# A change to a kernel

A Trainium2 kernel in raw Bass. Each change is traced through the code before it is run; then its result is given, and at the end why.

## The inputs

The reference program's inputs, by name, type and shape:

~~~text
L0_attn_x: float32 [4, 512, 512]
L0_attn_Wqk_w: float32 [128, 512]
L0_attn_Wqk_b: float32 [128]
L0_attn_Wv_w: float32 [64, 512]
L0_attn_Wv_b: float32 [64]
L0_attn_Wo_w: float32 [512, 64]
L0_attn_Wo_b: float32 [512]
L0_ffn_base_W: float32 [512, 512]
L0_ffn_base_b: float32 [512]
L0_ffn_router_W: float32 [15, 512]
L0_ffn_router_b: float32 [15]
L0_ffn_A: float32 [8, 16, 512]
L0_ffn_B: float32 [8, 512, 16]
L0_ffn_expert_map: int32 [15]
L0_c: float32 [4, 512]
L0_wmod: float32 [512, 3072]
L1_attn_wq: float32 [512, 512]
L1_attn_wk: float32 [512, 128]
L1_attn_wv: float32 [512, 128]
L1_attn_wo: float32 [512, 512]
L1_ffn_W: float32 [512, 512]
L1_ffn_b: float32 [512]
L1_ffn_Wq: float32 [256, 512]
L1_ffn_Wk: float32 [256, 512]
L1_ffn_A: float32 [8, 16, 512]
L1_ffn_Bm: float32 [8, 512, 16]
L1_c: float32 [4, 512]
L1_wmod: float32 [512, 3072]
~~~

## The kernel

This version passes the check below. Parts that the changes do not touch are left out, as marked.

~~~python
import concourse.bass as bass
from concourse import mybir
from contextlib import ExitStack
F32 = mybir.dt.float32
F32R = mybir.dt.float32r
BF16 = mybir.dt.bfloat16
I32 = mybir.dt.int32
ALU = mybir.AluOpType
ACT = mybir.ActivationFunctionType
AX = mybir.AxisListType
P = 128
D = 512
NB = 4
N = 512
TT = N // P
CH = D // P
EPS = 1e-5
GATE_MIN = 0.25
# ... lines 19 to 24 left out
MROW = 96
SEED = 1
MIN_R = 256
class Attn:
    def __init__(self, name, hd, kv, rep, steps, causal, scale, ones):
# ... lines 30 to 38 left out
        self.jobs = self.heads * TT
        self.groups = steps * self.nq * TT
        self.vch = kv * hd
# ... lines 42 to 45 left out
        self.kdma = 16 * 3 * (1 if rep == 1 else self.khs)
        self.qdma = 16 * 3
        self.mdma = 16 * 2
# ... lines 49 to 63 stand in the diff
XB = ["M0", "M1", "E0", "E1"]
# ... lines 65 to 79 stand in the diff
            uses[a.name][f"G{i % 2}"].append(j)
        uses[a.name]["high"] += [j for j in jobs if j[0] in "kqm"]
        for i in range(a.steps * a.jobs):
            uses[a.name][f"M{i % 2}"].append(i)
            uses[a.name][f"E{i % 2}"].append(i)
        for i in range(a.steps * a.nq):
            uses[a.name][f"V{i % 2}"].append(i)
# ... lines 87 to 94 left out
USES = job_tables()
class Sample:
    def __init__(self, turn, ahead=0):
        self.turn, self.ahead = turn, ahead
    def count(self, per, more):
        if isinstance(self.turn, int):
            return (self.turn + self.ahead) * per + more
        return self.turn * per + (self.ahead * per + more)
# ... lines 103 to 106 left out
ONCE = Sample(0)
def start(phase, bank):
    return SEED + sum(TURNS[p] * len(USES[p][bank]) for p in PHASES[:PHASES.index(phase)])
def before(phase, bank, job, smp):
    jobs = USES[phase][bank]
    base = 0 if bank == "high" else start(phase, bank)
    ahead = [j for j in jobs if str(j)[-1] == "'"]
    if not ahead:
        return smp.count(len(jobs), base + jobs.index(job))
    if isinstance(smp.turn, int) and smp.turn < 0:
        return base + ahead.index(job + "'")
    if smp.ahead:
        job += "'"
    if isinstance(smp.turn, int):
        jobs_here = [j for j in jobs if j not in ahead]
        return base + len(ahead) + smp.turn * len(jobs) + jobs_here.index(job)
    return smp.turn * len(jobs) + (base + len(ahead) + jobs.index(job))
def turn_start(phase, bank, smp):
    jobs = USES[phase][bank]
    return smp.count(len(jobs), start(phase, bank) + len([j for j in jobs if j[-1] == "'"]))
def g_bank(phase, job):
    here = USES[phase]["G0"]
    return "G0" if job in here or job + "'" in here else "G1"
def output_bank(phase, q):
    return (g_bank(phase, f"y{q}"), f"y{q}") if phase[0] == "a" else (XB[q], "y")
def build(nc, t):
    with ExitStack() as ctx:
        def sb(name, shape, dt=F32):
            return ctx.enter_context(nc.sbuf_tensor(name, shape, dt))
        def sem(name):
            return ctx.enter_context(nc.semaphore(name))
        x = sb("x", [P, NB * TT, D])
        xn = sb("xn", [P, TT, D])
        on = sb("on", [P, TT, D])
        hT = sb("hT", [P, CH, N])
        QS = sb("QS", [P, 16, N], F32R)
        KS = sb("KS", [P, 8, N], F32R)
        V = sb("V", [P, TT, 8, 32])
        PR = sb("PR", [P, 2, 4, N])
        partR = sb("partR", [P, 2, N], F32R)
        partL = sb("partL", [P, 2, N], F32R)
        kR = sb("kR", [P, N], F32R)
        kL = sb("kL", [P, N], F32R)
# ... lines 150 to 155 stand in the diff
        wbase = sb("wbase", [P, CH, D])
        war = sb("war", [P, CH, E * R + NMAP])
        wB = sb("wB", [E * R, D])
        wq1 = sb("wq1", [P, CH, D])
        wk1 = sb("wk1", [P, CH, P])
        wv1 = sb("wv1", [P, CH, P])
        wo1 = sb("wo1", [P, CH, D])
# ... lines 163 to 171 left out
        ident = sb("ident", [P, P])
# ... lines 173 to 177 left out
        cT = sb("cT", [P, 2, CH, NB])
        cE = sb("cE", [P, 2, CH, NB])
        cols = sb("cols", [P, 2, 4 * CH, NB])
# ... lines 181 to 183 left out
        rstd = sb("rstd", [P, TT])
# ... lines 185 to 191 left out
        rest = sb("rest", [P, TT, 16])
        sel = sb("sel", [P, TT, 16])
        lsum = sb("lsum", [P, TT])
# ... lines 195 to 203 stand in the diff
        qk = oT[:, 3, :].rearrange("p (a n) -> p a n", a=2)
        gates_dram = nc.dram_tensor("gates_scratch", (2, 2, NB, D), F32).ap()
        ps = {k: ctx.enter_context(nc.psum_tensor(k, [P, 512], F32)) for k in XB + ["G0", "G1"]}
        VV = ctx.enter_context(nc.psum_tensor("VV", [P, 2, 512], F32))
        ps["V0"], ps["V1"] = VV[:, 0, :], VV[:, 1, :]
        full = {k: sem(f"full_{k}") for k in BANKS if k[0] != "V"}
        read = {k: sem(f"read_{k}") for k in BANKS}
        ld = {k: sem(f"ld_{k}") for k in ("c", "x0", "x", "l0", "l0f", "l1", "l1f", "gates", "gate", "out")}
        ld_wmod = [sem(f"ld_wmod{n}") for n in range(6)]
        s_const = sem("s_const")
        s_constd = sem("s_constd")
        s_pad = sem("s_pad")
# ... lines 216 to 218 left out
        s_gate = sem("s_gate")
        s_vfill = sem("s_vfill")
        ph = {}
# ... lines 222 to 232 left out
        wmod_at = [[PR[:, 0, :, :], PR[:, 1, :, :], wq1[:, :, :], wo1[:, :, :], wbase[:, :, :], on[:, :, :]],
                   [wq1[:, :, :], wo1[:, :, :], on[:, :, :], PR[:, 0, :, :], PR[:, 1, :, :], wo1[:, :, :]]]
        def xt(smp, q, k=1):
            return x[:, bass.ds(smp.count(TT, q), k), :]
        def wait_alone(eng, s, value):
            eng.wait_ge(s, value)
            eng.sem_inc(s_apart, 1)
        @block.sync
        def _(sp):
            def chunks(w):
                return w.rearrange("(c p) n -> p c n", p=P)
            def row_to_all(dst, v, s):
                sp.dma_start(dst, v.rearrange("(a n) -> a n", a=1).to_broadcast([P, v.shape[0]])).then_inc(s, 16)
            def load_wmod(layer, n):
# ... lines 247 to 253 stand in the diff
                    .then_inc(ld["gate"], 16)
            def move(dst, src, s):
                sp.dma_start(dst.bitcast(F32), src.bitcast(F32)).then_inc(s, 16)
            def stack_maxima(a, step, smp):
                bank = g_bank(a.name, f"m{step}")
                sp.wait_ge(read[bank], before(a.name, bank, f"m{step}", smp) + 1)
                for row, part in ((MROW, mh), (MROW + a.khs, ml)):
                    move(QS[row:row + a.khs, step * a.rep:(step + 1) * a.rep, :], part[0:a.heads, :], ph[a.name]["mstack"])
            def stack_step0(step):
                for rows, part in ((0, partR), (32, partR), (64, partL)):
                    move(QS[rows:rows + 32, step, :], part[32 * step:32 * step + 32, 0, :], ph["a0"][f"qstack{step}"])
                for h in range(A0.khs * step, A0.khs * step + A0.khs):
                    for rows, part in ((0, partR), (32, partL), (64, partR)):
                        row, src = rows + A0.hd * (h % A0.khs), 64 + A0.hd * h
# ... lines 268 to 290 left out
            def stack_keys(half):
                for parity in range(A1.khs):
                    first = 4 * half + parity
                    src = 64 * half + 32 * parity
                    for rows, part in ((0, kR), (32, kL), (64, kR)):
                        row = rows + A1.hd * parity
                        move(KS[row:row + A1.hd, first:first + 3:2, :], part[src:src + 32, :], ph["a1"][f"kstack{half}"])
            def first1(nxt):
                projection_split("a1", "k", nxt)
                stack_keys(0)
# ... lines 301 to 306 stand in the diff
                stack_queries(2, nxt)
            def turn1(smp, nxt):
                stack_maxima(A1, 1, smp)
                stack_queries(3, smp)
                stack_maxima(A1, 2, smp)
                load_gate(1, 0, smp, "a1")
# ... lines 313 to 315 left out
                else:
                    for dst, src in ((wQK, "wQK1"), (wA1, "wA1")):
                        sp.dma_start(dst[:, :, :], chunks(t[src])).then_inc(ld["l1f"], 16)
# ... lines 319 to 339 left out
            sp.dma_start(wv0[:, :, :], chunks(t["wv0"])).then_inc(ld["l0"], 16)
# ... lines 341 to 347 left out
            sp.dma_start(war[:, :, :], chunks(t["war"])).then_inc(ld["l0f"], 16)
# ... lines 349 to 353 left out
            first0(Sample(-1, 1))
            sp.dma_start(wbase[:, :, :], chunks(t["wbase"])).then_inc(ld["l0f"], 16)
            for n in (0, 1):
# ... lines 357 to 363 stand in the diff
            with sp.Fori(0, 1) as b:
# ... lines 365 to 371 stand in the diff
            with sp.Fori(0, NB - 1) as b:
                load_gate(0, 1, Sample(b, 1), "f0")
            sp.wait_ge(ph["f0"]["xadd"], SEED + NB * TT)
            sp.dma_start(wbase[:, :, :], chunks(t["wW1"])).then_inc(ld["l1f"], 16)
            sp.dma_start(wB[:, :], t["wB1"]).then_inc(ld["l1f"], 16)
# ... lines 377 to 383 stand in the diff
            sp.wait_ge(ph["a1"]["xadd"], SEED + NB * TT)
            with sp.Fori(0, NB) as b:
                smp = Sample(b)
                load_gate(1, 1, smp, "f1")
                wait_alone(sp, ph["f1"]["xadd"], smp.count(TT, SEED + TT))
                sp.dma_start(t["out"][bass.ds(b, 1), :, :].rearrange("a (t p) d -> p (a t) d", p=P),
                             xt(smp, 0, TT)).then_inc(ld["out"], 16)
            sp.wait_ge(ld["out"], 16 * NB)
        @block.gpsimd
        def _(gp):
            for dst, value in ((ident[:, :], 0.0), (maskf[:, :], 0.0), (padc[:, :, :], 0.0), (half[:, :], -0.5)):
                gp.memset(dst, value).then_inc(s_const, 1)
            gp.wait_ge(s_const, 4)
# ... lines 397 to 410 left out
            def reciprocal_deviation(s, smp):
                wait_alone(gp, s["stats"], smp.count(TT, TT))
                gp.tensor_scalar(vareps[:, :], mv[:, :, 1], EPS, None, ALU.add).then_inc(s["vareps"], 1)
                gp.wait_ge(s["vareps"], smp.count(1, 1))
                gp.tensor_tensor(rstd[:, :], vareps[:, :], half[:, :], ALU.pow).then_inc(s["rstd"], 1)
# ... lines 416 to 424 left out
            def mask_group(g, smp):
                kt = g % TT
                for n in (4 * g + 2, 4 * g + 3):
                    wait_alone(gp, read[f"E{n % 2}"], before("a1", f"E{n % 2}", n, smp) + 1)
                v = PR[:, g % 2, :, kt * P:(kt + 1) * P]
                gp.affine_select(out=v, in_=v, compare_op=ALU.is_ge, fill=0.0, base=0,
                                 pattern=[[0, 4], [1, P]], channel_multiplier=-1).then_inc(ph["a1"][f"pd{g % 2}"], 1)
# ... lines 432 to 439 left out
            def turn1(smp, nxt):
                each = A1.nq * TT
                for g in range(A1.groups):
                    if nxt and g == A1.turn_step * each + each // 2 - 1:
                        reciprocal_deviation(ph["a1"], nxt)
                    if not nxt and g == (A1.steps - 1) * each + 1:
# ... lines 446 to 457 stand in the diff
            loop(gp, turn("f1", None))
        @block.scalar
        def _(act):
            def modulated(phase, c, smp):
                layer, kind = int(phase[1]), 2 * (phase[0] == "f")
                bank = g_bank(phase, f"t{c}")
                act.wait_ge(full[bank], before(phase, bank, f"t{c}", smp) + 1)
                b = smp.count(1, 0)
                act.activation(hT[:, c, :], ps[bank][:, :], ACT.Identity,
                               scale=cols[:, layer, (kind + 1) * CH + c, bass.ds(b, 1)],
                               bias=cols[:, layer, kind * CH + c, bass.ds(b, 1)]).then_inc(read[bank], 1)
            def high_part(a, job, smp):
                s = ph[a.name]
                if a.rep == 1:
                    for n in range(a.kgroups):
                        act.wait_ge(s[f"kstack{n}"], smp.count(a.kdma, SEED))
# ... lines 474 to 503 left out
            def exp_step(a, step, smp):
                for i in range(a.jobs):
                    n = step * a.jobs + i
                    g = n // 4
                    q0 = (g % TT) * P if a.causal else 0
                    bank = f"E{n % 2}"
                    if n % 4 == 0:
                        act.wait_ge(ph[a.name][f"pv{g % 2}"], smp.count(a.groups // 2, g // 2 + SEED))
                    if i > 4 * TT and i % (4 * TT) == 4:
                        copy_out(a, step * a.nq + i // (4 * TT) - 1, smp)
                    act.wait_ge(full[bank], before(a.name, bank, n, smp) + 1)
# ... lines 515 to 517 left out
            def outputs_turned(a, c, smp):
                bank = g_bank(a.name, f"c{c}")
                act.wait_ge(full[bank], before(a.name, bank, f"c{c}", smp) + 1)
                act.activation(oT[0:a.orows, c, :], ps[bank][0:a.orows, :], ACT.Copy).then_inc(read[bank], 1)
            def job(a, j, smp):
                if j[0] == "t":
                    modulated(a.name, int(j[1]), smp)
                elif j[0] in "kq":
                    high_part(a, j, smp)
                elif j[0] == "m":
# ... lines 528 to 533 stand in the diff
                    for j in a.after[step]:
                        if j[-1] != "'":
                            job(a, j, smp)
                        elif nxt:
                            job(a, j[:-1], nxt)
            def attention(a):
                for j in a.ahead:
                    job(a, j, Sample(-1, 1))
                act.wait_ge(ld["gates"], 32 * (int(a.name[1]) + 1))
                loop(act, lambda smp, nxt: attention_turn(a, smp, nxt))
            def feed(phase):
# ... lines 545 to 548 left out
                def turn(smp, nxt):
                    if phase == "f1":
                        for q in range(TT):
                            bank = g_bank("f1", f"s{q}")
                            act.wait_ge(full[bank], before("f1", bank, f"s{q}", smp) + 1)
                            act.wait_ge(read[bank], before("f1", bank, f"s{q}", smp))
                            act.activation(qs[:, q % 2, :], ps[bank][:, 0:E * DK], ACT.Copy).then_inc(s["qs"], 1)
# ... lines 556 to 560 left out
                    bank = g_bank(phase, "w")
                    act.wait_ge(full[bank], before(phase, bank, "w", smp) + 1)
                    act.activation(oT[:, 1, :], ps[bank][:, :], ACT.Copy).then_inc(read[bank], 1)
                first(Sample(-1, 1))
                loop(act, turn)
# ... lines 566 to 603 stand in the diff
                wait_alone(dve, ph[phase]["bn"], smp.count(TT, TT))
                for q in range(TT):
                    dve.bn_aggr(mv[:, q, :], st[:, q, :]).then_inc(ph[phase]["stats"], 1)
            def tile_normalised(phase, q, smp):
                dve.wait_ge(ph[phase]["rstd"], smp.count(1, 1))
                dve.tensor_scalar(xn[:, q, None, :], xt(smp, q), mv[:, q, 0:1], rstd[:, q:q + 1],
                                  ALU.subtract, ALU.mult).then_inc(ph[phase]["xn"], 1)
            def normalise(phase, smp):
                for q in range(TT):
                    tile_statistics(phase, q, smp)
                sample_statistics(phase, smp)
                for q in range(TT):
                    tile_normalised(phase, q, smp)
            def low_part(a, job, smp):
# ... lines 618 to 626 left out
                elif job[0] == "m":
                    dst, high = ml[0:a.heads, :], mh[0:a.heads, :]
                else:
# ... lines 630 to 637 stand in the diff
                    dve.tensor_tensor(dst, src, bv[:, None, :].rearrange("p a (h d) -> p a h d", d=a.hd)
# ... lines 639 to 645 stand in the diff
                    bank = f"M{n % 2}"
# ... lines 647 to 652 stand in the diff
                        elif i == TT:
                            sample_statistics(a.name, nxt)
                        elif i >= a.jobs - TT:
                            tile_normalised(a.name, i - (a.jobs - TT), nxt)
            def heads_normalised(a, n, smp):
                s = ph[a.name]
                bank = g_bank(a.name, f"o{n}")
                dve.wait_ge(full[bank], before(a.name, bank, f"o{n}", smp) + 1)
# ... lines 661 to 666 left out
            def output_tile(phase, q, bias, smp):
                s = ph[phase]
                bank, job = output_bank(phase, q)
                if q == 0:
                    wait_alone(dve, ld["gate"], smp.count(16, 16 * (gate_turn[phase] + 1)))
                dve.wait_ge(full[bank], before(phase, bank, job, smp) + 1)
                dve.wait_ge(s["xadd"], smp.count(TT, SEED + max(q - 1, 0)))
                if bias is None:
                    dve.tensor_tensor(tile2[:, q % 2, :], ps[bank][:, :], gate[:, :], ALU.mult).then_inc(read[bank], 1)
                    return
                dve.tensor_tensor(tile2[:, q % 2, :], ps[bank][:, :], bias, ALU.add).then_inc(read[bank], 1)
                dve.wait_ge(read[bank], before(phase, bank, job, smp) + 1)
                dve.tensor_tensor(tile2[:, q % 2, :], tile2[:, q % 2, :], gate[:, :], ALU.mult).then_inc(s["gated"], 1)
            def fill_values(a):
                done = 2 * (a is A1)
                dve.memset(V[:, :, :, :], 0.0).then_inc(s_vfill, 1)
                dve.wait_ge(s_vfill, done + 1)
                dve.memset(V[:, :, :, a.hd], a.ones).then_inc(s_vfill, 1)
                dve.wait_ge(s_vfill, done + 2)
# ... lines 686 to 692 stand in the diff
                elif j[0] == "y":
                    output_tile(a.name, int(j[1]), bias, smp)
            def first_normalised(phase, prev):
                dve.wait_ge(ph[prev]["xadd"], SEED + TT)
                normalise(phase, Sample(-1, 1))
# ... lines 698 to 713 left out
            def expert_weights0(smp):
                s = ph["f0"]
                S = 9
                def after(n):
# ... lines 718 to 723 left out
                dve.tensor_reduce(lmax[:, :], lg[:, :, 0:NMAP], AX.X, ALU.max).then_inc(s["step"], 1)
# ... lines 725 to 728 left out
                dve.tensor_reduce(lsum[:, :], lg[:, :, 0:NMAP], AX.X, ALU.add).then_inc(s["step"], 1)
# ... lines 730 to 739 left out
                dve.tensor_tensor(sel[:, :, 0:NMAP], lg[:, :, 0:NMAP], rest[:, :, 0:NMAP], ALU.subtract).then_inc(s["step"], 1)
# ... lines 741 to 744 left out
                dve.tensor_reduce(wexp[:, :, :], wsel[:, :, :, :], AX.X, ALU.add).then_inc(s["step"], 1)
# ... lines 746 to 753 left out
            def expert_weights1(smp):
                s = ph["f1"]
                S = 8
                def after(n):
# ... lines 758 to 767 left out
                dve.tensor_reduce(lmax[:, :], lg[:, :, 0:E], AX.X, ALU.max).then_inc(s["step"], 1)
# ... lines 769 to 772 left out
                dve.tensor_reduce(lsum[:, :], lg[:, :, 0:E], AX.X, ALU.add).then_inc(s["step"], 1)
# ... lines 774 to 784 left out
            def feed(phase, prev, weights, bias, onward):
                def turn(smp, nxt):
                    weights(smp)
                    if nxt:
                        dve.wait_ge(ph[prev]["xadd"], nxt.count(TT, SEED + TT))
# ... lines 790 to 796 left out
            dve.tensor_scalar(cE[:, :, :, :], cE[:, :, :, :], 1.0, None, ALU.add).then_inc(s_silu, 1)
# ... lines 798 to 800 left out
            dve.tensor_tensor(cT[:, :, :, :], cT[:, :, :, :], cE[:, :, :, :], ALU.mult).then_inc(s_silu, 1)
            dve.wait_ge(s_const, 6)
            dve.tensor_copy(identb[:, :], ident[:, :]).then_inc(s_constd, 1)
            dve.tensor_copy(maskb[:, :], maskf[:, :]).then_inc(s_constd, 1)
            def first_sample(a, bias):
# ... lines 806 to 831 stand in the diff
            for e in range(E):
                dve.tensor_scalar(onehot[:, e, :], emapf[:, :], float(e), LORA_SCALE0, ALU.is_equal, ALU.mult)\
                    .then_inc(s_constd, 1)
            dve.wait_ge(s_constd, 3 + E)
            feed("f0", "a0", expert_weights0, bbase[:, :], "a1")
            fill_values(A1)
            first_sample(A1, None)
            dve.wait_ge(ph["f0"]["xadd"], SEED + NB * TT)
            attention_loop(A1, None, "f1")
            dve.wait_ge(ld["l1f"], 16 * 5)
# ... lines 842 to 865 stand in the diff
                bank = g_bank(phase, f"t{c}")
                pe.wait_ge(read[bank], before(phase, bank, f"t{c}", smp))
                for q in range(TT):
                    mm = pe.transpose(ps[bank][:, q * P:(q + 1) * P], xn[:, q, c * P:(c + 1) * P], ident[:, :])
                mm.then_inc(full[bank], 1)
            def hT_ready(phase, smp):
                for c in range(CH - 2, CH):
                    bank = g_bank(phase, f"t{c}")
                    pe.wait_ge(read[bank], before(phase, bank, f"t{c}", smp) + 1)
            def project(a, job, w, smp):
                bank = g_bank(a.name, job)
                pe.wait_ge(read[bank], before(a.name, bank, job, smp))
                for c in range(CH):
                    mm = pe.matmul(ps[bank][:, :], w[:, c, :], hT[:, c, :], start=(c == 0), stop=(c == CH - 1))
                mm.then_inc(full[bank], 1)
# ... lines 881 to 890 stand in the diff
                h, qt = i // TT, i % TT
                kh = step * a.khs + h // a.rep
                slot = step if a.rep == 1 else step * 4 + h % a.rep
                bank = f"M{n % 2}"
                if i == 0:
                    pe.wait_ge(ph[a.name][f"qstack{step}"], smp.count(a.qdma, SEED + a.qdma))
                if i == 0 or a.rep == 1 and i % TT == 0:
                    group = kh if a.rep == 1 else step // 2
                    pe.wait_ge(ph[a.name][f"kstack{group}"], smp.count(a.kdma, SEED + a.kdma))
                pe.wait_ge(read[bank], before(a.name, bank, n, smp))
                cols_ = max(MIN_R, (qt + 1) * P) if a.causal else N
                mm = pe.matmul(ps[bank][:, 0:cols_], QS[0:MROW, slot, qt * P:(qt + 1) * P], KS[0:MROW, kh, 0:cols_],
                               start=True, stop=not a.causal)
                if a.causal:
                    mm = pe.matmul(ps[bank][:, qt * P:(qt + 1) * P], identb[:, :], maskb[:, :], start=False, stop=True)
                mm.then_inc(full[bank], 1)
            def maxima_turned(a, step, smp):
# ... lines 908 to 911 left out
                for q in range(TT):
                    mm = pe.transpose(ps[bank][0:a.heads, q * P:(q + 1) * P], mcol[:, step % 2, q, 0:a.heads], ident[:, :])
                mm.then_inc(full[bank], 1)
            def key_major(a, step, i, smp):
# ... lines 916 to 921 left out
                q0 = min(kt * P, N - MIN_R) if a.causal else 0
                bank = f"E{n % 2}"
                if i == 0:
                    pe.wait_ge(ph[a.name]["mstack"], smp.count(a.steps * a.mdma, (step + 1) * a.mdma + SEED))
                pe.wait_ge(read[bank], before(a.name, bank, n, smp))
                pe.matmul(ps[bank][:, q0:N], KS[:, kh, kt * P:(kt + 1) * P], QS[:, slot, q0:N],
                          start=True, stop=True).then_inc(full[bank], 1)
            def value_product(a, step, gi, smp):
                g = step * a.nq * TT + gi
                kt = gi % TT
                quad = step * a.nq + gi // TT
# ... lines 933 to 939 stand in the diff
                if a.causal:
                    pe.wait_ge(ph[a.name][f"pd{g % 2}"], smp.count(a.groups // 2, g // 2 + 1))
                if kt == 0:
                    pe.wait_ge(read[bank], before(a.name, bank, quad, smp))
                for i, (_, k) in enumerate(a.quads[gi // TT]):
                    mm = pe.matmul(ps[bank][32 * i:32 * i + 32, q0:N], V[:, kt, step * a.khs + k, :],
                                   PR[:, g % 2, i, q0:N], start=(kt == 0), stop=(kt == TT - 1))
                mm.then_inc(ph[a.name][f"pv{g % 2}"], 1)
            def heads_turned(a, n, smp):
# ... lines 949 to 951 left out
                for q in range(TT):
                    mm = pe.transpose(ps[bank][:, q * P:(q + 1) * P], tile2[:, n % 2, q * P:(q + 1) * P], ident[:, :])
                mm.then_inc(full[bank], 1)
            def outputs_turned(a, c, smp):
                if c == 0:
                    for n in (a.steps * a.nq - 2, a.steps * a.nq - 1):
                        bank = g_bank(a.name, f"o{n}")
                        wait_alone(pe, read[bank], before(a.name, bank, f"o{n}", smp) + 1)
                bank = g_bank(a.name, f"c{c}")
                wait_alone(pe, read[bank], before(a.name, bank, f"c{c}", smp))
                for q in range(TT):
# ... lines 963 to 968 stand in the diff
                        pe.wait_ge(read[bank], before(a.name, bank, f"c{c}", smp) + 1)
                bank = g_bank(a.name, f"y{q}")
                pe.wait_ge(read[bank], before(a.name, bank, f"y{q}", smp))
                for c in range(a.oc):
                    rhs = w[:, :] if a.oc == 1 else w[:, c, :]
                    mm = pe.matmul(ps[bank][:, :], oT[0:a.orows, c, q * P:(q + 1) * P], rhs,
                                   start=(c == 0), stop=(c == a.oc - 1))
                mm.then_inc(full[bank], 1)
            def job(a, j, w, smp):
                kind, n = j[0], int(j[1:] or 0)
                if kind == "t":
                    turned(a.name, n, smp)
                    if n == CH - 1:
                        hT_ready(a.name, smp)
                elif kind == "k":
                    project(a, j, w["k"], smp)
                elif kind == "q":
# ... lines 986 to 991 stand in the diff
                    heads_turned(a, n, smp)
                elif kind == "c":
                    outputs_turned(a, n, smp)
                elif kind == "y":
                    output(a, n, w["o"], smp)
            def first_sample(a, w):
# ... lines 998 to 1006 stand in the diff
                for step in range(a.steps):
                    lag = 0
# ... lines 1009 to 1030 left out
            def feed(phase):
# ... lines 1032 to 1034 left out
                def turn(smp, nxt):
# ... lines 1036 to 1038 left out
                    for q in range(TT):
# ... lines 1040 to 1043 left out
                        for c in range(CH):
                            mm = pe.matmul(dst, hT[:, c, q * P:(q + 1) * P], w[:, c, :], start=(c == 0), stop=(c == CH - 1))
                    mm.then_inc(ph[phase]["ar"], 1)
                    if phase == "f1":
                        for q in range(TT):
                            bank = g_bank(phase, f"s{q}")
                            pe.wait_ge(read[bank], before(phase, bank, f"s{q}", smp))
                            for c in range(CH):
                                mm = pe.matmul(ps[bank][:, :], hT[:, c, q * P:(q + 1) * P], wQK[:, c, :],
                                               start=(c == 0), stop=(c == CH - 1))
                            mm.then_inc(full[bank], 1)
# ... lines 1055 to 1063 left out
                    for q in range(TT):
                        mm = pe.transpose(ps[bank][:, q * P:(q + 1) * P], hw[:, q, :], ident[:, :])
                    mm.then_inc(full[bank], 1)
                    pe.wait_ge(read[bank], before(phase, bank, "w", smp) + 1)
                    for q in range(TT):
# ... lines 1069 to 1098 stand in the diff
def kernel(**inputs):
    import numpy as np
    import concourse.bacc as bacc
# ... lines 1102 to 1109 left out
    data = {
        "x": g["L0_attn_x"],
        "c0": g["L0_c"].T, "c1": g["L1_c"].T, "wmod0": g["L0_wmod"], "wmod1": g["L1_wmod"],
        "wqk0": wqk.T, "bqk0": bqk, "wv0": g["L0_attn_Wv_w"].T, "bv0": g["L0_attn_Wv_b"],
        "wo0": g["L0_attn_Wo_w"].T, "bo0": g["L0_attn_Wo_b"],
        "wbase": g["L0_ffn_base_W"].T, "bbase": g["L0_ffn_base_b"],
# ... lines 1116 to 1135 left out
~~~

## The check

Each version is built for the chip and then run in the instruction-level simulator with its race detector on. The run must end, and the outputs must be finite and agree with the reference within bounds. A version can fail by a data race, a semaphore race, a deadlock, NaN or inf, wrong values, a read of memory that it has not written, or a refusal by the build. The simulator fills memory that was never written with NaN and refuses most reads of bytes that still belong to an earlier tile. The race detector takes semaphore waits and drains, with what follows from them, as order. Queue order serves between TensorE's matmuls and transposes, except in the row-tile case below; on another engine it does not order a compute instruction's write after an earlier compute instruction's read, whatever the distance. It also counts as data races, when nothing orders them, two engines on one PSUM bank and 32-partition quadrant, reads included; two matmuls from different row tiles of one tiling mode into one bank and quadrant; and two Pool instructions in which different Q7 cores both read or both write the same 16 partitions, the cores being counted from each operand's start partition. A wait on an engine's compute instruction covers its earlier compute instructions. Most reads of SBUF or PSUM bytes last written under another tensor's name are refused, padding included.

## Change 1, to the kernel above

~~~diff
--- before.py
+++ after.py
@@ -49,15 +49,16 @@
         turned = [f"t{c}'" for c in range(CH)]
         last = [f"c{c}" for c in range(self.oc)] + [f"y{q}" for q in range(TT)]
         if rep == 1:
-            self.after = [["m1"] + turned + ["q0'", "o0"], ["m0'", "o1", "v'"] + last]
+            self.after = [["m1"] + turned + ["q0'", "o0", "v'"], ["m0'", "o1", "w'"] + last]
             self.lag = 8
         else:
-            self.after = [["m1", "q3", "o0", "o1"], ["m2"] + turned + ["k'", "o2", "o3"],
-                          ["m3", "q0'", "q1'", "o4", "o5"], ["m0'", "o6", "o7", "v'", "q2'"] + last]
+            self.after = [["m1", "q3", "o0", "o1"], ["m2"] + turned + ["k'", "v'", "o2", "o3"],
+                          ["m3", "q0'", "q1'", "o4", "o5"], ["m0'", "o6", "o7", "w'", "q2'"] + last]
             self.lag = 0
         self.ahead = [j[:-1] for jobs in self.after for j in jobs if j[-1] == "'"]
         first = self.ahead.index("m0")
         self.first, self.second = self.ahead[:first], self.ahead[first:]
+        self.mod_after = [1 + i * self.jobs // 8 for i in range(6)]
         self.turn_step = 0 if rep == 1 else 1
 A0 = Attn("a0", 8, 8, 1, 2, False, 1.0, 8.0)
 A1 = Attn("a1", 16, 8, 4, 4, True, 16.0 ** -0.5, 1.0)
@@ -65,15 +66,16 @@
 BANKS = XB + ["V0", "V1", "G0", "G1"]
 PHASES = ["mod0", "a0", "mod1a", "f0", "mod1b", "a1", "f1"]
 TURNS = {"mod0": 1, "mod1a": 1, "mod1b": 1, "a0": NB, "a1": NB, "f0": NB, "f1": NB}
+MOD_FIRST = [("row", 0), ("row", 1), ("col", 0), ("col", 1)]
+MOD_REST = [("row", 3), ("row", 4), ("col", 3), ("row", 2), ("col", 4), ("row", 5)]
+MOD_PLACE = {0: 0, 1: 1, 3: 0, 4: 1, 2: 0, 5: 1}
 def mod_phase(layer, n):
     return "mod0" if layer == 0 else "mod1a" if n < 2 else "mod1b"
 def job_tables():
     uses = {p: {k: [] for k in BANKS + ["high"]} for p in PHASES}
     for layer in (0, 1):
-        for n in (0, 1, 3, 4):
-            uses[mod_phase(layer, n)]["M0"].append(f"col{n}")
-        for n in (2, 5):
-            uses[mod_phase(layer, n)]["M1"].append(f"gate{n}")
+        for kind, n in MOD_FIRST + MOD_REST:
+            uses[mod_phase(layer, n)]["E0" if kind == "row" else "E1"].append(f"{kind}{n}")
     for a in (A0, A1):
         jobs = [j for step in a.after for j in step]
         for i, j in enumerate(jobs):
@@ -150,6 +152,7 @@
         tile2 = sb("tile2", [P, 2, D])
         oT = sb("oT", [P, CH, N])
         gate = sb("gate", [P, D])
+        vT = sb("vT", [P, N])
         wqk0 = sb("wqk0", [P, CH, P])
         wv0 = sb("wv0", [P, CH, A0.vch])
         wo0 = sb("wo0", [A0.och, D])
@@ -195,9 +198,8 @@
         lrec = sb("lrec", [P, TT])
         wsel = sb("wsel", [P, TT, E, NMAP])
         wexp = sb("wexp", [P, TT, E])
-        grow = oT[0:NB, 0, :]
-        gabs = oT[0:NB, 2, :]
-        gsign = oT[0:NB, 3, :]
+        modrow = oT[0:NB, 0:2, :]
+        bounded = oT[0:NB, 2:4, :]
         hw = oT[:, 0, :].rearrange("p (t n) -> p t n", t=TT)
         hwT = oT[:, 1, :].rearrange("p (t n) -> p t n", t=TT)
         qs = oT[:, 2, :].rearrange("p (a n) -> p a n", a=2)
@@ -247,7 +249,7 @@
                 sp.dma_start(wmod_at[layer][n], chunks(t[f"wmod{layer}"])[:, :, n * D:(n + 1) * D]).then_inc(ld_wmod[n], 16)
             def store_gate(layer, which):
                 sp.wait_ge(s_gate, (2 * layer + which) * 5 + 5)
-                sp.dma_start(gates_dram[layer, which], gabs).then_inc(ld["gates"], 16)
+                sp.dma_start(gates_dram[layer, which], bounded[:, which, :]).then_inc(ld["gates"], 16)
             def load_gate(layer, which, smp, phase):
                 wait_alone(sp, ph[phase]["xadd"], smp.count(TT, SEED))
                 sp.dma_start(gate[:, :], gates_dram[layer, which, bass.ds(smp.count(1, 0), 1), :].to_broadcast([P, D]))\
@@ -301,6 +303,8 @@
                 stack_queries(0, nxt)
                 stack_queries(1, nxt)
                 stack_keys(1)
+                sp.wait_ge(full["E0"], start("a1", "E0"))
+                sp.dma_start(wo1[:, :, :], chunks(t["wo1"])).then_inc(ld["l1"], 16)
                 store_gate(1, 0)
                 store_gate(1, 1)
                 stack_maxima(A1, 0, nxt)
@@ -357,7 +361,7 @@
                 load_wmod(1, n)
             sp.wait_ge(ld["gates"], 32)
             loop(sp, turn0)
-            sp.wait_ge(full["E1"], start("f0", "E1"))
+            sp.wait_ge(full["E1"], start("mod1a", "E1"))
             for parity in range(2):
                 sp.wait_ge(ph["a0"][f"pv{parity}"], SEED + NB * A0.groups // 2)
             sp.wait_ge(ph["a0"]["xadd"], SEED + NB * TT)
@@ -365,7 +369,7 @@
                 load_gate(0, 1, Sample(b), "f0")
             for n in (3, 4, 2):
                 load_wmod(1, n)
-            sp.wait_ge(full["M0"], start("f0", "M0"))
+            sp.wait_ge(full["E0"], start("f0", "E0"))
             for dst, src in ((wk1, "wk1"), (wv1, "wv1"), (wq1, "wq1")):
                 sp.dma_start(dst[:, :, :], chunks(t[src])).then_inc(ld["l1"], 16)
             load_wmod(1, 5)
@@ -377,7 +381,6 @@
             row_to_all(bo[:, :], t["b1"], ld["l1f"])
             sp.wait_ge(s_pad, 3)
             first1(Sample(-1, 1))
-            sp.dma_start(wo1[:, :, :], chunks(t["wo1"])).then_inc(ld["l1"], 16)
             sp.wait_ge(ld["gates"], 64)
             sp.wait_ge(ph["f0"]["xadd"], SEED + NB * TT)
             loop(sp, turn1)
@@ -446,12 +449,13 @@
                         reciprocal_deviation(ph["f1"], Sample(-1, 1))
                     mask_group(g, smp)
                 residual("a1", smp)
+            reciprocal_deviation(ph["a0"], Sample(-1, 1))
+            gp.wait_ge(ph["a0"]["rstd"], 1)
             gp.memset(QS[MROW:P, :, :].bitcast(F32), 0.0).then_inc(s_pad, 1)
             gp.wait_ge(s_pad, 1)
             clear_keys(0)
-            reciprocal_deviation(ph["a0"], Sample(-1, 1))
             loop(gp, turn("a0", "f0"))
-            gp.wait_ge(full["E1"], start("f0", "E1"))
+            gp.wait_ge(full["E1"], start("mod1a", "E1"))
             clear_keys(1)
             loop(gp, turn("f0", "a1"))
             loop(gp, turn1)
@@ -528,6 +532,10 @@
                     max_high(a, int(j[1]), smp)
                 elif j[0] == "c":
                     outputs_turned(a, int(j[1]), smp)
+                elif j[0] == "v":
+                    bank = g_bank(a.name, "v")
+                    act.wait_ge(full[bank], before(a.name, bank, "v", smp) + 1)
+                    act.activation(vT[0:a.vch, :], ps[bank][0:a.vch, :], ACT.Copy).then_inc(read[bank], 1)
             def attention_turn(a, smp, nxt):
                 for step in range(a.steps):
                     exp_step(a, step, smp)
@@ -566,38 +574,40 @@
             act.wait_ge(ld["c"], 32)
             act.activation(cE[:, :, :, :], cT[:, :, :, :], ACT.Exp, scale=-1.0).then_inc(s_silu_e, 1)
             act.wait_ge(ld["l0"], 16 * 6)
-            act.wait_ge(read["M0"], SEED + 2)
+            act.wait_ge(read["E1"], SEED + 2)
             attention(A0)
-            act.wait_ge(read["M0"], start("a0", "M0"))
+            act.wait_ge(read["E1"], start("a0", "E1"))
             feed("f0")
-            act.wait_ge(read["M0"], start("f0", "M0"))
+            act.wait_ge(read["E1"], start("f0", "E1"))
             attention(A1)
-            act.wait_ge(read["M0"], start("a1", "M0"))
+            act.wait_ge(read["E1"], start("a1", "E1"))
             feed("f1")
         @block.vector
         def _(dve):
-            def modulation_columns(layer, n):
+            def modulation_row(layer, n):
+                m, place = mod_phase(layer, n), MOD_PLACE[n]
+                row = modrow[:, place, :]
+                dve.wait_ge(full["E0"], before(m, "E0", f"row{n}", ONCE) + 1)
+                dve.tensor_scalar(row, ps["E0"][0:NB, :], 1.0 if n in (1, 4) else 0.0, None, ALU.add).then_inc(read["E0"], 1)
+                if n not in (2, 5):
+                    return
+                g, done = bounded[:, n // 3, :], (2 * layer + n // 3) * 5
+                dve.wait_ge(read["E0"], before(m, "E0", f"row{n}", ONCE) + 1)
+                dve.tensor_scalar(g, row, -1.0, None, ALU.mult).then_inc(s_gate, 1)
+                dve.wait_ge(s_gate, done + 1)
+                dve.tensor_tensor(g, g, row, ALU.max).then_inc(s_gate, 1)
+                dve.wait_ge(s_gate, done + 2)
+                dve.tensor_scalar(g, g, GATE_MIN, None, ALU.max).then_inc(s_gate, 1)
+                dve.tensor_scalar(row, row, 0.0, 2.0, ALU.is_ge, ALU.mult).then_inc(s_gate, 1)
+                dve.wait_ge(s_gate, done + 4)
+                dve.scalar_tensor_tensor(out=g, in0=row, scalar=-1.0, in1=g, op0=ALU.add, op1=ALU.mult).then_inc(s_gate, 1)
+            def modulation_column(layer, n):
                 m, kind = mod_phase(layer, n), {0: 0, 1: 1, 3: 2, 4: 3}[n]
-                dve.wait_ge(full["M0"], before(m, "M0", f"col{n}", ONCE) + 1)
-                dve.tensor_scalar(cols[:, layer, kind * CH:(kind + 1) * CH, :],
-                                  ps["M0"][:, 0:CH * NB].rearrange("p (c b) -> p c b", c=CH), float(kind % 2), None, ALU.add)\
-                    .then_inc(read["M0"], 1)
-            def bounded_gate(layer, n):
-                m, done = mod_phase(layer, n), (2 * layer + n // 3) * 5
-                dve.wait_ge(full["M1"], before(m, "M1", f"gate{n}", ONCE) + 1)
-                if done:
-                    dve.wait_ge(ld["gates"], 16 * (done // 5))
-                dve.tensor_copy(grow, ps["M1"][0:NB, :]).then_inc(read["M1"], 1)
-                dve.wait_ge(read["M1"], before(m, "M1", f"gate{n}", ONCE) + 1)
-                dve.tensor_scalar(gabs, grow, -1.0, None, ALU.mult).then_inc(s_gate, 1)
-                dve.tensor_scalar(gsign, grow, 0.0, 2.0, ALU.is_ge, ALU.mult).then_inc(s_gate, 1)
-                dve.wait_ge(s_gate, done + 2)
-                dve.tensor_tensor(gabs, gabs, grow, ALU.max).then_inc(s_gate, 1)
-                dve.wait_ge(s_gate, done + 3)
-                dve.tensor_scalar(gabs, gabs, GATE_MIN, None, ALU.max).then_inc(s_gate, 1)
-                dve.wait_ge(s_gate, done + 4)
-                dve.scalar_tensor_tensor(out=gabs, in0=gsign, scalar=-1.0, in1=gabs,
-                                         op0=ALU.add, op1=ALU.mult).then_inc(s_gate, 1)
+                dve.wait_ge(full["E1"], before(m, "E1", f"col{n}", ONCE) + 1)
+                dve.tensor_copy(cols[:, layer, kind * CH:(kind + 1) * CH, :],
+                                ps["E1"][:, 0:CH * NB].rearrange("p (c b) -> p c b", c=CH)).then_inc(read["E1"], 1)
+            def modulation(layer, kind, n):
+                (modulation_row if kind == "row" else modulation_column)(layer, n)
             def tile_statistics(phase, q, smp):
                 dve.bn_stats(st[:, q, :], xt(smp, q)).then_inc(ph[phase]["bn"], 1)
             def sample_statistics(phase, smp):
@@ -630,8 +640,8 @@
                     dst, high = partL[:, int(job[1]) % 2, :], partR[:, int(job[1]) % 2, :]
                 dve.tensor_tensor(dst, ps[bank][0:dst.shape[0], :], high.bitcast(F32), ALU.subtract).then_inc(read[bank], 1)
             def values(a, smp):
-                bank = g_bank(a.name, "v")
-                dve.wait_ge(full[bank], before(a.name, bank, "v", smp) + 1)
+                bank = g_bank(a.name, "w")
+                dve.wait_ge(full[bank], before(a.name, bank, "w", smp) + 1)
                 src = ps[bank][:, 0:TT * a.vch].rearrange("p (t h d) -> p t h d", t=TT, d=a.hd)
                 dst = V[:, :, :, 0:a.hd]
                 if a is A0:
@@ -639,7 +649,7 @@
                                       .to_broadcast([P, TT, a.kv, a.hd]), ALU.add).then_inc(read[bank], 1)
                 else:
                     dve.tensor_copy(dst, src).then_inc(read[bank], 1)
-            def maxima(a, step, smp, nxt=None):
+            def maxima(a, step, smp, nxt=None, between=None):
                 for i in range(a.jobs):
                     n = step * a.jobs + i
                     h, qt = i // TT, i % TT
@@ -647,6 +657,8 @@
                     dve.wait_ge(full[bank], before(a.name, bank, n, smp) + 1)
                     dve.tensor_reduce(mcol[:, step % 2, qt, h:h + 1], ps[bank][:, 0:(qt + 1) * P if a.causal else N],
                                       AX.X, ALU.max, negate=True).then_inc(read[bank], 1)
+                    if between:
+                        between(i)
                     if nxt:
                         if i < TT:
                             tile_statistics(a.name, i, nxt)
@@ -686,7 +698,7 @@
             def attention_job(a, j, bias, smp):
                 if j[0] in "kqm":
                     low_part(a, j, smp)
-                elif j[0] == "v":
+                elif j[0] == "w":
                     values(a, smp)
                 elif j[0] == "o":
                     heads_normalised(a, int(j[1]), smp)
@@ -806,26 +818,21 @@
                 smp = Sample(-1, 1)
                 for j in a.first:
                     attention_job(a, j, bias, smp)
-                modulation_rest(int(a.name[1]))
-                maxima(a, 0, smp)
+                maxima(a, 0, smp, between=lambda i: i in a.mod_after
+                       and modulation(int(a.name[1]), *MOD_REST[a.mod_after.index(i)]))
                 for j in a.second:
                     attention_job(a, j, bias, smp)
-            def modulation_rest(layer):
-                for n in (3, 4):
-                    modulation_columns(layer, n)
-                for n in (2, 5):
-                    bounded_gate(layer, n)
-            for n in (0, 1):
-                modulation_columns(0, n)
+            fill_values(A0)
+            dve.wait_ge(ld["x0"], 16)
+            normalise("a0", Sample(-1, 1))
+            for kind, n in MOD_FIRST:
+                modulation(0, kind, n)
             dve.wait_ge(ld["l0"], 16 * 6)
-            dve.wait_ge(ld["x0"], 16)
-            fill_values(A0)
-            normalise("a0", Sample(-1, 1))
             first_sample(A0, bo[:, :])
             dve.wait_ge(ld["x"], 16 * (NB - 1))
             attention_loop(A0, bo[:, :], "f0")
-            for n in (0, 1):
-                modulation_columns(1, n)
+            for kind, n in MOD_FIRST:
+                modulation(1, kind, n)
             dve.wait_ge(ld["l0f"], 16 * 6)
             dve.tensor_copy(emapf[:, :], emap[:, :]).then_inc(s_constd, 1)
             dve.wait_ge(s_constd, 3)
@@ -842,24 +849,22 @@
             feed("f1", "a1", expert_weights1, bo[:, :], None)
         @block.tensor
         def _(pe):
-            def modulation_columns(layer, n):
+            def modulation(layer, kind, n):
                 m = mod_phase(layer, n)
-                pe.wait_ge(ld_wmod[n], 16 * (layer + 1))
-                pe.wait_ge(read["M0"], before(m, "M0", f"col{n}", ONCE))
-                w = wmod_at[layer][n]
-                for o in range(CH):
+                if kind == "row":
+                    pe.wait_ge(ld_wmod[n], 16 * (layer + 1))
+                    pe.wait_ge(read["E0"], before(m, "E0", f"row{n}", ONCE))
                     for c in range(CH):
-                        mm = pe.matmul(ps["M0"][:, o * NB:(o + 1) * NB], w[:, c, o * P:(o + 1) * P], cT[:, layer, c, :],
+                        mm = pe.matmul(ps["E0"][0:NB, :], cT[:, layer, c, :], wmod_at[layer][n][:, c, :],
                                        start=(c == 0), stop=(c == CH - 1))
-                mm.then_inc(full["M0"], 1)
-            def modulation_gate(layer, n):
-                m = mod_phase(layer, n)
-                pe.wait_ge(ld_wmod[n], 16 * (layer + 1))
-                pe.wait_ge(read["M1"], before(m, "M1", f"gate{n}", ONCE))
-                for c in range(CH):
-                    mm = pe.matmul(ps["M1"][0:NB, :], cT[:, layer, c, :], wmod_at[layer][n][:, c, :],
-                                   start=(c == 0), stop=(c == CH - 1))
-                mm.then_inc(full["M1"], 1)
+                    mm.then_inc(full["E0"], 1)
+                else:
+                    pe.wait_ge(read["E0"], before(m, "E0", f"row{n}", ONCE) + 1)
+                    pe.wait_ge(read["E1"], before(m, "E1", f"col{n}", ONCE))
+                    for c in range(CH):
+                        mm = pe.transpose(ps["E1"][:, c * NB:(c + 1) * NB], modrow[:, MOD_PLACE[n], c * P:(c + 1) * P],
+                                          ident[0:NB, 0:NB])
+                    mm.then_inc(full["E1"], 1)
             def turned(phase, c, smp):
                 if c == 0:
                     pe.wait_ge(ph[phase]["xn"], smp.count(TT, TT))
@@ -881,10 +886,17 @@
             def project_values(a, w, smp):
                 bank = g_bank(a.name, "v")
                 pe.wait_ge(read[bank], before(a.name, bank, "v", smp))
-                for q in range(TT):
-                    for c in range(CH):
-                        mm = pe.matmul(ps[bank][:, q * a.vch:(q + 1) * a.vch], hT[:, c, q * P:(q + 1) * P], w[:, c, :],
-                                       start=(c == 0), stop=(c == CH - 1))
+                for c in range(CH):
+                    mm = pe.matmul(ps[bank][0:a.vch, :], w[:, c, :], hT[:, c, :], start=(c == 0), stop=(c == CH - 1))
+                mm.then_inc(full[bank], 1)
+            def values_turned(a, smp):
+                bank = g_bank(a.name, "v")
+                wait_alone(pe, read[bank], before(a.name, bank, "v", smp) + 1)
+                bank = g_bank(a.name, "w")
+                wait_alone(pe, read[bank], before(a.name, bank, "w", smp))
+                for q in range(TT):
+                    mm = pe.transpose(ps[bank][:, q * a.vch:(q + 1) * a.vch], vT[0:a.vch, q * P:(q + 1) * P],
+                                      ident[0:a.vch, 0:a.vch])
                 mm.then_inc(full[bank], 1)
             def query_major(a, step, i, smp):
                 n = step * a.jobs + i
@@ -933,7 +945,7 @@
                 q0 = kt * P if a.causal else 0
                 bank = f"V{quad % 2}"
                 if g == 0:
-                    b_ = g_bank(a.name, "v")
+                    b_ = g_bank(a.name, "w")
                     pe.wait_ge(read[b_], turn_start(a.name, b_, smp))
                 for n in (4 * g + 2, 4 * g + 3):
                     pe.wait_ge(read[f"E{n % 2}"], before(a.name, f"E{n % 2}", n, smp) + 1)
@@ -963,6 +975,8 @@
                     mm = pe.transpose(ps[bank][0:a.orows, q * P:(q + 1) * P], on[:, q, c * P:c * P + a.orows], ident[:, :])
                 mm.then_inc(full[bank], 1)
             def output(a, q, w, smp):
+                if q == 0 and a is A1:
+                    pe.wait_ge(ld["l1"], 16 * 4)
                 if q == 0:
                     for c in range(a.oc):
                         bank = g_bank(a.name, f"c{c}")
@@ -986,6 +1000,8 @@
                     project(a, j, w["q"][:, :, n * P:(n + 1) * P], smp)
                 elif kind == "v":
                     project_values(a, w["v"], smp)
+                elif kind == "w":
+                    values_turned(a, smp)
                 elif kind == "m":
                     maxima_turned(a, n, smp)
                 elif kind == "o":
@@ -998,9 +1014,10 @@
                 smp = Sample(-1, 1)
                 for j in a.first:
                     job(a, j, w, smp)
-                modulation_rest(int(a.name[1]))
                 for i in range(a.jobs):
                     query_major(a, 0, i, smp)
+                    if i in a.mod_after:
+                        modulation(int(a.name[1]), *MOD_REST[a.mod_after.index(i)])
                 for j in a.second:
                     job(a, j, w, smp)
             def attention_turn(a, w, smp, nxt):
@@ -1069,30 +1086,23 @@
                         pe.matmul(ps[XB[q]][:, :], hwT[:, q, :], wB[:, :], start=False, stop=True).then_inc(full[XB[q]], 1)
                 first(Sample(-1, 1))
                 loop(pe, turn)
-            def modulation_rest(layer):
-                for n in (3, 4):
-                    modulation_columns(layer, n)
-                for n in (2, 5):
-                    modulation_gate(layer, n)
             pe.wait_ge(s_silu, 3)
             pe.wait_ge(s_const, 5)
-            pe.wait_ge(s_constd, 2)
-            for n in (0, 1):
-                modulation_columns(0, n)
+            for kind, n in MOD_FIRST:
+                modulation(0, kind, n)
             pe.wait_ge(ld["l0"], 16 * 6)
             pe.wait_ge(s_vfill, 2)
             w0 = {"q": wqk0, "v": wv0, "o": wo0}
             first_sample(A0, w0)
             attention_loop(A0, w0)
             pe.wait_ge(ld["l0f"], 16 * 6)
-            for n in (0, 1):
-                modulation_columns(1, n)
+            for kind, n in MOD_FIRST:
+                modulation(1, kind, n)
             feed("f0")
             pe.wait_ge(s_vfill, 4)
             w1 = {"k": wk1, "v": wv1, "q": wq1, "o": wo1}
             pe.wait_ge(ld["l1"], 16 * 3)
             first_sample(A1, w1)
-            pe.wait_ge(ld["l1"], 16 * 4)
             attention_loop(A1, w1)
             pe.wait_ge(ld["l1f"], 16 * 5)
             feed("f1")
~~~

### Trace

1. The diff, in order.
   - `Attn`: "v" splits into `v'` (earlier) and `w'` (old place); `mod_after` is new.
   - Tables: modulation moves from M0/M1 to E0 (rows) and E1 (columns).
   - SBUF: `vT` [128,512]; `modrow`/`bounded` replace `grow`, `gabs`, `gsign` in `oT`.
   - SP: `store_gate` source, `wo1` load moved into `first1`, thresholds on `full["E0"]` and `full["E1"]`.
   - Pool: a0's `reciprocal_deviation` precedes the QS memset; one E1 threshold.
   - ACT: new v job; `read["E1"]` waits replace M0.
   - DVE: row, gate and column code; `values` reads w's bank; `maxima` takes `between`; start-up reordered.
   - PE: rows and transposes, `values_turned`, `ld["l1"]` wait moved, `s_constd` wait dropped.

2. Counts for the interleave. Step jobs are 4 heads × 4 = 16 for a0 (`khs` 4, `rep` 1) and 8 × 4 = 32 for a1. `mod_after` is [1,3,5,7,9,11] and [1,5,9,13,17,21], so all six entries fire. PE issues query i and then the modulation; DVE does maximum i and then its half. At a0 i=1 PE issues row3, at i=3 row4, at i=5 col3, which waits `read["E0"]` from DVE's row3 after i=1. No later PE instruction is needed for that, so no cycle arises here.

3. Does `modrow` get overwritten early? Place 0 holds row0, row3, row2; place 1 holds row1, row4, row5. PE order is row0,row1,col0,col1,row3,row4,col3,row2,col4,row5. DVE writes row3 after `full["E0"]` of row3, whose matmul follows col0; row2 follows col3; row5 follows col4. The Trainium skill (TensorE) states that MATMULs start and complete in program order, so each overwrite is ordered after the transpose's read. Each transpose waits `before(... row{n}) + 1` on `read["E0"]`, so it reads a finished row.

4. Gate chain on DVE. `done` is 0, 5, 10, 15 for (layer,n) = (0,2),(0,5),(1,2),(1,5). Negation gives done+1, max done+2; then the floor on `g` and the sign written in place on `row` give done+3 and done+4; the last gives done+5. The in-place sign must follow two reads of `row`; `s_gate, done + 2` covers both. `store_gate` waits 5, 10, 15, 20, which matches. The +1.0 goes to rows 1 and 4, the former odd kinds, so values agree.

5. The old `if done: dve.wait_ge(ld["gates"], ...)` is gone. Can layer 1 overwrite `bounded` while layer 0's DMA reads it? ACT waits `ld["gates"], 32` before the a0 loop; its later work feeds PE, and DVE's layer 1 rows wait on PE's later E0 matmuls. The order follows transitively. The same ACT wait orders attention's `oT` writes after the gates, and a0's last `oT` reads precede mod1a's row matmul in PE order. The f0 scratch in `oT` is likewise consumed by PE before mod1b's rows.

6. E-bank handover. mod0 uses E0 six times and E1 four times, so a0's first E1 exponent job needs `read["E1"]` at SEED+4, after DVE read col4. The two increments with different owners are serialised through PE's waits. ACT's SEED+2 before a0 means col0 and col1; `start("a0","E1")` means all four before f0; `start("f0","E1")` includes mod1a's two. SP's and Pool's `start("mod1a","E1")` equals the end of a0's E1 jobs, which is what KS reuse needs; PR reuse rests on SP's `pv` waits. With `start("f0","E1")` it would now include col0 and col1, so the threshold change preserves the meaning.

7. Weight buffers. Layer 1 row0 lies in wq1, row1 in wo1, row5 in wo1 again. SP waits `full["E0"], start("f0","E0")`, after both row0 and row1 matmuls, before reloading wq1 and wo1. Final `wo1` waits `start("a1","E0")`, the matmul of row5. At that point SP has already issued `stack_queries(0)` and `stack_keys(0)`, which step 0 of a1 needs, so PE can reach row5 at i=21. PE's first `ld["l1"]` wait of 48 cannot be met by `wo1`, because that load depends on row5, after the wait. Output at `q == 0` waits 64. Layer 0's reuse of wq1, wo1 and wbase follows `first0`; its gate stores are among the omitted lines 268 to 290. If `first0` stores the gates before `stack_step0(0)`, SP would block on row5 while PE waits for `kstack`. That order is not printed.

8. PE operands. A column transpose takes [4,128] with `ident[0:4,0:4]` to [128,4]; four fill columns 0 to 15, exactly what DVE reads. Value projection gives [64 or 128, 512], one bank; ACT copies to `vT`, and transposes with `ident[0:vch,0:vch]` give [128,vch] at q·vch, at most 512 columns. The layout "(t h d)" in `values` matches, and a0's bias is still per column. Every `vT` byte read is written under that name by ACT, and `read` of v is awaited. Next `vT` write follows `full` of the next v, after w in PE order.

9. Is V overwritten during value products? DVE writes V after `full` of w, and w follows o1 (a0) or o7 (a1), whose heads need the finished products. `value_product` at g=0 now waits on w's bank, so V is refilled first. Job indices: a0 v=7 (G1), w=10 (G0); a1 v=10 (G0), w=21 (G1). Lists are built from the same order all engines follow.

10. Could ACT's v job block its own supplier? In a0, ACT reaches `v'` after `exp_step(0)`; PE's `v'` follows o0, which needs the copy of quad 0. The condition `i > 4 * TT` never holds for 16 jobs, and the printed `attention_turn` has no copy, so the last copy lies in `exp_step`, before the jobs, in lines left out. PE's exact use of `lag` is also omitted. ACT already blocks on `q0'` there. Nothing printed closes a cycle.

11. First sample order: `ahead` for a0 is t0..t3,q0,v,m0,w, so `first` ends at v and `second` is m0,w. For a1, `first` is t,k,v,q0,q1 and `second` m0,w,q2. ACT, DVE and PE follow the same lists, so `v` precedes its `w`.

12. Start-up. DVE normalises before MOD_FIRST; it needs only `x0` and Pool's `rstd`. Pool's reciprocal now precedes the memset and depends on `stats`, not on PE, so no cycle. The dropped `s_constd, 2` protected `identb` and `maskb`, used only by causal a1; `s_vfill, 4` on DVE comes after those copies and covers them. `ident` is read under `s_const, 5`, unchanged.

13. Space: `vT` adds 2 KiB per partition. Several allocations are left out, so the total cannot be formed.

14. Forecast: no printed line yields a fault. The riskiest new access is row5's `wo1` followed by the final `wo1` load, closed by `sp.wait_ge(full["E0"], start("a1", "E0"))`. The residual risk is a hang through the unseen order in `first0` or PE's lag.

Verdict before the run: it passes the check (chance of passing: 75 in 100).

### Result

The version passed the check.

## Why change 1 passed

A near version failed with a data race:

~~~text
RaceCondition: Serialization hazard (Pool instruction with Q7 core 6 writing SBUF partitions 96-111 then Pool instruction with Q7 core 0 writing SBUF partitions 96-111): the earlier instruction is Pool instruction #17 and engine Pool is only synchronized with Pool instructions through #16 when the current instruction issues; two Q7 cores both reading, or both writing, the same 16 SBUF partitions at the same time can corrupt data and hang the Pool engine (seen on trn2 hardware). Make the Pool engine wait for the earlier instruction's completion before it issues the current one.
Earlier instruction:
[cut]
~~~

From that version to this one:

~~~diff
--- before.py
+++ after.py
@@ -451,4 +451,5 @@
                 residual("a1", smp)
             reciprocal_deviation(ph["a0"], Sample(-1, 1))
+            gp.wait_ge(ph["a0"]["rstd"], 1)
             gp.memset(QS[MROW:P, :, :].bitcast(F32), 0.0).then_inc(s_pad, 1)
             gp.wait_ge(s_pad, 1)
~~~

The change moves `reciprocal_deviation(ph["a0"], Sample(-1, 1))` in front of the memset of `QS[MROW:P, :, :]`. Its last Pool instruction, the `ALU.pow`, writes `rstd` from partition 0, so Q7 core 6 writes partitions 96-111. The memset starts at partition 96 because `MROW = 96`, so core 0 writes the same partitions. The buffers differ, but the rule goes by partitions. The Trainium skill's GPSIMD page says that consecutive Pool instructions are no barrier between cores; the message supplies the rule that two cores writing the same 16 partitions are a hazard.

The line that orders the pair is `gp.wait_ge(ph["a0"]["rstd"], 1)`. For `Sample(-1, 1)` the pow makes the first increment of that semaphore, so the wait holds the memset until the pow is complete. The near version differs only by lacking this line, and its message gives core 6, then core 0, on partitions 96-111. The earlier instruction, #17, is likely the pow, and the synchronised #16 likely the `vareps` add, which `gp.wait_ge(s["vareps"], ...)` covers.

Before the change the memset came first, and `gp.wait_ge(s_pad, 1)` followed it before any `rstd` write. Nothing was run on a chip.

The trace in hindsight. The forecast was right. The deciding place was missed, though: step 1 lists the moved `reciprocal_deviation` but not the added `rstd` wait, and step 12 tests the move only for a cycle ("depends on `stats`, not on PE"), not for two Q7 cores on partitions 96-111. Step 14 names `wo1` as the riskiest access, while the near version's run shows the Pool pair breaking.

Step 7 on the order in `first0`, step 10 on the last copy and PE's `lag`, and step 13 on the space total rested on left-out lines. The pass settles these for this version under the check: no hang, and the build accepts the allocation.

To carry over. When a Pool instruction is moved next to another whose operand starts at a different partition, map each operand's Q7 cores from its own start and check that a completion wait stands between two writes to the same 16 partitions, even in different buffers.
